# A change to a kernel

A Trainium2 kernel in raw Bass. Each change is traced through the code before it is run; then its result is given, and at the end why.

## The inputs

From the reference program:

~~~python
kernel_name = 'mk_adj_resnorm_d1_adj_r2_537992'
_drawn_inputs = setup_inputs
def setup_inputs(seed: int=0):
    np.random.seed(seed)
    _w = jnp.asarray
    def _rec_inputs():
        import jax
        import jax.numpy as jnp
        _gk = jax.random.key(seed)
        x = -0.0002422 + 1 * jax.random.normal(jax.random.fold_in(_gk, 1), (128, 128, 512), jnp.float32)
        _a = jax.random.bernoulli(jax.random.fold_in(_gk, 2), 0.125, (128, 128, 128))
        adj = _a.astype(jnp.int32)
        return (x, adj)
    x, adj = _rec_inputs()
    def _L0_gnn_setup():
        import jax, jax.numpy as jnp
        import numpy as np
        IN_DIM = 512
        OUT_DIM = 512
        BATCH = 128
        NUM_OBJS = 100
        key = jax.random.key(seed)
        k1, k2, k3, k4, k5 = jax.random.split(key, 5)
        stdv = 1.0 / np.sqrt(OUT_DIM)
        feature = jax.random.normal(k1, (BATCH, NUM_OBJS, IN_DIM), dtype=jnp.float32)
        graph = jax.random.randint(k2, (BATCH, NUM_OBJS, NUM_OBJS), 0, 2, dtype=jnp.int32)
        weight = jax.random.uniform(k3, (IN_DIM, OUT_DIM), dtype=jnp.float32, minval=-stdv, maxval=stdv)
        wq = jax.random.uniform(k4, (IN_DIM, OUT_DIM), dtype=jnp.float32, minval=-stdv, maxval=stdv)
        wk = jax.random.uniform(k5, (IN_DIM, OUT_DIM), dtype=jnp.float32, minval=-stdv, maxval=stdv)
        return {'feature': feature, 'graph': graph, 'weight': weight, 'wq': wq, 'wk': wk}
    _L0_gnn_all = _L0_gnn_setup()
    _L0_gnn_in = {k: v for k, v in _L0_gnn_all.items() if k in ('weight', 'wq', 'wk')}
    del _L0_gnn_all
    return {'x': x, 'adj': adj, 'L0_gnn_weight': _L0_gnn_in['weight'], 'L0_gnn_wq': _L0_gnn_in['wq'], 'L0_gnn_wk': _L0_gnn_in['wk']}
def setup_inputs(seed=0):
    import zlib
    import numpy as np
    out = dict(_drawn_inputs(seed))
    spreads = {}
    factors = {}
    for name, (base, spread) in spreads.items():
        noise = np.random.default_rng([zlib.crc32(name.encode()), seed]).standard_normal(out[name].shape)
        drawn = base * np.exp(spread * noise) if base else spread * noise
        out[name] = jnp.asarray(drawn.astype(out[name].dtype))
    for name, factor in factors.items():
        out[name] = (out[name] * factor).astype(out[name].dtype)
    return out
~~~

## The kernel

This version passes the check below. Parts that the changes do not touch are left out, as marked.

~~~python
from contextlib import ExitStack
import concourse.bass as bass
from concourse import mybir
F32 = mybir.dt.float32
F32R = mybir.dt.float32r
BF16 = mybir.dt.bfloat16
I32 = mybir.dt.int32
ALU = mybir.AluOpType
ACT = mybir.ActivationFunctionType
AX_X = mybir.AxisListType.X
P = 128
BANK = 512
HALF = 256
EPS = 1e-5
WARM_UP = 16
A11, A12, A22, S1, S2, S3, S4 = range(7)
# ... lines 17 to 19 left out
FIRST = 2
A21 = S4
WHOLE = 8
def graph_attention_layernorm(nc, xt, x, adjt, w, wqt, wkt, out):
    pairs = xt.shape[0]
    nodes, d = x.shape[1], x.shape[2]
    chunks = d // P
# ... lines 27 to 31 left out
    with ctx:
        def sb(name, shape, dt=F32, to=ctx):
            return to.enter_context(nc.sbuf_tensor(name, shape, dt))
        def sem(name):
            return ctx.enter_context(nc.semaphore(name))
        m_hi, m_lo = sb("m_hi", [P, 7, 2, HALF], F32R), sb("m_lo", [P, 7, 2, HALF], F32R)
        wy_hi, wy_lo = sb("wy_hi", [P, 4, 2, BANK], F32R), sb("wy_lo", [P, 4, 2, BANK], F32R)
        wr_hi, wr_lo = sb("wr_hi", [P, 3, 2, HALF], F32R), sb("wr_lo", [P, 3, 2, HALF], F32R)
# ... lines 40 to 52 left out
        with ExitStack() as setup:
            wq_hi, wq_lo = sb("wq_hi", [P, chunks, d], F32R, setup), sb("wq_lo", [P, chunks, d], F32R, setup)
            wk_hi, wk_lo = sb("wk_hi", [P, chunks, d], F32R, setup), sb("wk_lo", [P, chunks, d], F32R, setup)
            wqt_raw, wkt_raw = sb("wqt_raw", [P, chunks, d], F32, setup), sb("wkt_raw", [P, chunks, d], F32, setup)
            mt = sb("mt", [P, 4, 2, HALF], F32, setup)
            w_raw = sb("w_raw", [P, chunks, d], F32, setup)
            wt = sb("wt", [P, 4, 2, HALF], F32, setup)
        early_raw = [t[:, :, :].rearrange("p a (b c) -> p (a b) c", b=2) for t in (wqt_raw, wkt_raw)]
        xo_hi = [xo_hi0, sb("xo_hi1", [P, 7, 2, HALF], F32R)]
        xo_lo = [xo_lo0, sb("xo_lo1", [P, 7, 2, HALF], F32R)]
        v_hi = [sb(f"v_hi{s}", [P, 2 * d], F32R) for s in range(2)]
        v_lo = [sb(f"v_lo{s}", [P, 2 * d], F32R) for s in range(2)]
        x_in = [sb(f"x_in{s}", [P, 2, d]) for s in range(2)]
# ... lines 66 to 77 stand in the diff
        attended = bank[6:8]
        m_at = (0, 6)
        m_bank = [bank[m_at[i // 2] + i % 2] for i in range(chunks)]
        first_banks = (y_a, y_b), (v_c, y_c)
        def each_chunk(t, blocks):
            return t[:, blocks, :, :].rearrange("p k c n -> p c k n")
        def block_of(t, h, g):
            return t[:, 2 * h - 2:2 * h, (g - 1) * HALF:g * HALF]
# ... lines 86 to 91 left out
        def raw_of(r, k):
            if isinstance(r, int) and r * 4 + k in (2, 3):
                return early_raw[k % 2]
            return raw[k % 2]
        def each_pair(t):
            return t.rearrange("p (a b) -> p a b" if len(t.shape) == 2 else "p n (a b) -> p n a b", b=P)
# ... lines 98 to 104 stand in the diff
        stored = [sem(f"stored{s}") for s in range(4)]
        m_done, y_done, v_done, attn_done = sem("m_done"), sem("y_done"), sem("v_done"), sem("attn_done")
        half_set, zeros_set = sem("half_set"), sem("zeros_set")
        wqk_hi_done, wqk_split = sem("wqk_hi_done"), sem("wqk_split")
        m_copied, m_hi_done, m_split = sem("m_copied"), sem("m_hi_done"), sem("m_split")
        first_x_hi = [sem(f"first_x_hi{s}") for s in range(2)]
        first_x_lo = [sem(f"first_x_lo{s}") for s in range(2)]
        first_y_done, first_y_hi, first_y_lo = sem("first_y_done"), sem("first_y_hi"), sem("first_y_lo")
        first_v_done, first_v_hi, first_v_lo = sem("first_v_done"), sem("first_v_hi"), sem("first_v_lo")
        mt_done = sem("mt_done")
        wt_done, w_hi_done, wt_hi_done = sem("wt_done"), sem("w_hi_done"), sem("wt_hi_done")
        w_split, wt_split = sem("w_split"), sem("wt_split")
        x_hi_done = [sem(f"x_hi_done{s}") for s in range(2)]
        y_s1, y_c11_hi, y_c11_copied, y_hi_done = sem("y_s1"), sem("y_c11_hi"), sem("y_c11_copied"), sem("y_hi_done")
        v_s1, v_c11_hi, v_rest_hi, alpha_copied = sem("v_s1"), sem("v_c11_hi"), sem("v_rest_hi"), sem("alpha_copied")
        exp_done, p_hi_done, squared, normalised = sem("exp_done"), sem("p_hi_done"), sem("squared"), sem("normalised")
        x_lo_a = [sem(f"x_lo_a{s}") for s in range(2)]
        y_u2, y_u3, y_c22, y_c21, y_c12, y_c11_lo = (
            sem("y_u2"), sem("y_u3"), sem("y_c22"), sem("y_c21"), sem("y_c12"), sem("y_c11_lo"))
        v_u2, v_u3, v_c22, v_c21, v_c12, v_c11_lo, v_rest_lo = (
            sem("v_u2"), sem("v_u3"), sem("v_c22"), sem("v_c21"), sem("v_c12"), sem("v_c11_lo"), sem("v_rest_lo"))
        y_d_second, y_dc21_lo = sem("y_d_second"), sem("y_dc21_lo")
        alpha_added, masked_done, max_done, inv_done, p_lo_done = (
            sem("alpha_added"), sem("masked_done"), sem("max_done"), sem("inv_done"), sem("p_lo_done"))
        residual_done, mean_done, var_done = sem("residual_done"), sem("mean_done"), sem("var_done")
        x_sums = [sem(f"x_sums{s}") for s in range(2)]
        x_lo_s = [sem(f"x_lo_s{s}") for s in range(2)]
        y_d_first, y_lo_done = sem("y_d_first"), sem("y_lo_done")
        kept_done, rstd_done, offset_done = sem("kept_done"), sem("rstd_done"), sem("offset_done")
# ... lines 134 to 136 left out
        def there(r, k):
            return not isinstance(r, int) or 0 <= 4 * r + k < pairs
# ... lines 139 to 142 left out
        def _(sp):
            def load_raw(r, k):
                sp.dma_start(raw_of(r, k)[:, 0:4, :], xt[r * 4 + k, :, :, :]).then_inc(raw_loaded[k % 2], 16)
            def next_raw(r, k):
                sp.wait_ge(x_lo_a[k % 2], (r * 2 + k // 2 - 1) * 2)
                sp.wait_ge(x_lo_s[k % 2], (r * 2 + k // 2 - 1) * 2)
                load_raw(r, k)
            def half(r, k):
                q = r * 4 + k
                if there(r, k + 2):
                    if there(r, k):
                        sp.wait_ge(kept_done, q + 1)
                    sp.dma_start(adj_in[k % 2][:, :, :], adjt[q + 2, :, :, :]).then_inc(adj_loaded[k % 2], 16)
                if k % 2 == 0 and seven(r, k) and there(r, k + 5):
                    next_raw(r, k + 5)
                if there(r, k - 2):
                    sp.wait_ge(normalised, q - 1)
                    s = (k - 2) % 4
                    sp.dma_start(out_q[q - 2, :, :, :], x_in[s][:, :, :]).then_inc(stored[s], 16)
                if there(r, k + 1):
                    s = (k + 1) % 4
                    if there(r, k - 3):
                        sp.wait_ge(stored[s], (r + (k + 1) // 4) * 16)
                    elif q == 1:
                        sp.wait_ge(w_split, W_PARTS)
                        sp.wait_ge(wt_split, WT_PARTS)
                    sp.dma_start(x_in[s][:, :, :], x_q[q + 1, :, :, :]).then_inc(x_loaded[s], 16)
                if k % 2 == 0 and there(r, k) and there(r, k + 6):
                    next_raw(r, k + 6)
            for o in range(chunks):
# ... lines 173 to 191 stand in the diff
            half(-1, 3)
            for k in range(4):
                half(0, k)
            with sp.Fori(1, rounds - 2) as r:
                for k in range(4):
                    half(r, k)
            for k in range(4):
                half(rounds - 2, k)
            for k in range(4):
                half(rounds - 1, k)
            half(rounds, 0)
            for b in range(2):
                sp.wait_ge(normalised, pairs + b)
                sp.dma_start(out_q[pairs - 1, :, b, :], x_in[3][:, b, :]).then_inc(stored[3], 16)
            for s in range(4):
                sp.wait_ge(stored[s], rounds * 16 + (16 if s == 3 else 0))
        @block.tensor
        def _(pe):
            def product(to, left, right, opens):
                (l_hi, l_lo), (r_hi, r_lo) = left, right
                for c in range(2):
                    for n, (lt, rt) in enumerate([(l_hi, r_hi), (l_hi, r_lo), (l_lo, r_hi)]):
                        last = nc.tensor.matmul(to, lt[:, c, :], rt[:, c, :], start=opens and c == n == 0,
                                                stop=c == 1 and n == 2, skip_group_check=not opens)
                return last
            def y_product(k, j, s, to, opens=False):
                cols = slice(j * P, (j + 1) * P)
                return product(to[:, 0:HALF], (m_hi[:, k, :, cols], m_lo[:, k, :, cols]),
                               (xo_hi[s][:, k, :, :], xo_lo[s][:, k, :, :]), opens).then_inc(y_done, 1)
            def v_product(k, slot, s, to, opens=False):
                nodes_of = slice(slot * P, (slot + 1) * P)
                left = xo_hi[s][:, k, :, nodes_of], xo_lo[s][:, k, :, nodes_of]
                if k in (A11, A12, A22, S1):
                    cols = slice(slot * P, slot * P + HALF + P)
# ... lines 226 to 229 left out
            def whole_y(k, j, right, to, opens=False):
                cols = slice(j * P, (j + 1) * P)
# ... lines 232 to 235 left out
            def whole_v(k, beside, slot, to, alpha, opens=False):
                nodes_of = slice(slot * P, (slot + 1) * P)
                left = xo_hi[0][:, k, :, nodes_of], xo_lo[0][:, k, :, nodes_of]
                cols = slice(slot * P, slot * P + HALF + P) if alpha else slice(P, P + HALF)
                return product(to, left, (wy_hi[:, beside, :, cols], wy_lo[:, beside, :, cols]), opens
                               ).then_inc(first_v_done, 1)
            def first_step(j):
                one, other = first_banks[j]
                if j == 0:
                    for pp in range(2):
                        pe.wait_ge(first_x_lo[pp], 2)
                    pe.wait_ge(m_split, M_NTH[A11])
# ... lines 248 to 251 left out
                if j == 0:
                    for pp in range(2):
                        pe.wait_ge(first_x_lo[pp], 3)
                    pe.wait_ge(m_split, M_NTH[A12])
                whole_y(A12, j, 1, one)
                if j == 0:
                    pe.wait_ge(m_split, M_NTH[S4])
                whole_y(S4, j, 1, other)
            def first_half(k):
                u, j, slot = k + 2, k, k
                with_alpha = slice(0, HALF + P)
                left, right = slice(0, HALF), slice(HALF, BANK)
# ... lines 264 to 266 left out
                            pe.wait_ge(first_y_lo, free)
                        pe.wait_ge(m_split, M_NTH[product_of])
                    y_product(product_of, j, 1, to, opens)
                if k == 0:
                    pe.wait_ge(x_lo_a[1], 1)
                else:
# ... lines 273 to 279 stand in the diff
                whole_v(A21, S1, slot, v_c[:, with_alpha], True, opens=True)
                if k == 0:
                    pe.wait_ge(x_lo_s[1], 1)
                else:
                    pe.wait_ge(y_c21, 1)
                y(S2, y_b, 2, opens=True)
                if k == 0:
                    pe.wait_ge(mt_done, 4)
                else:
                    pe.wait_ge(first_v_lo, 3)
                whole_v(A11, S1, slot, v_b[:, left], False, opens=True)
                whole_v(A11, A11, slot, v_a[:, with_alpha], True, opens=True)
                if k == 1:
                    pe.wait_ge(y_c12, 1)
                y(S1, y_c, 4, opens=True)
# ... lines 295 to 300 stand in the diff
                pe.wait_ge(y_s1, k + 1)
                y(A12, y_a, 0)
                whole_v(A12, A22, slot, v_b[:, left], False)
                if k == 1:
                    attend(0, 0)
                pe.wait_ge(y_u3, k + 1)
                y(A22, y_b, 0)
                whole_v(A12, A12, slot, v_a[:, with_alpha], True)
                if k == 0:
                    pe.wait_ge(x_lo_s[1], 2)
# ... lines 311 to 313 left out
            def half(r, k):
                q = r * 4 + k
                u = q + 2
                n, m = q - FIRST, u - FIRST
# ... lines 318 to 321 left out
                has_v, has_y = there(r, k), there(r, k + 2)
                after_v = seven(r, k - 1)
                if has_v:
                    pe.wait_ge(y_c11_lo, n - slot + 2)
                    if slot == 1:
                        pe.wait_ge(y_lo_done, group * 3 + 2)
# ... lines 328 to 334 stand in the diff
                if has_y:
                    if j == 0:
                        pe.wait_ge(x_lo_a[1], next_group * 2 + 1)
                    pe.wait_ge(y_c11_lo, m)
                    y_product(A11, j, s_next, y_a, opens=True)
                if has_v:
                    if after_v:
# ... lines 342 to 347 stand in the diff
                    if j == 0:
                        pe.wait_ge(x_lo_s[1], next_group * 2 + 1)
                    pe.wait_ge(y_c21, m)
                    y_product(S2, j, s_next, y_b, opens=True)
                if has_v:
                    if after_v:
                        pe.wait_ge(v_c12, n)
                    else:
                        pe.wait_ge(wt_split, 2)
# ... lines 357 to 373 left out
                if has_y:
                    if j == 0:
                        pe.wait_ge(x_lo_a[1], next_group * 2 + 2)
# ... lines 377 to 380 left out
                if has_v:
                    if not after_v:
                        pe.wait_ge(wt_split, 3)
# ... lines 384 to 391 left out
                if has_y:
                    if j == 0:
                        pe.wait_ge(x_lo_s[1], next_group * 2 + 2)
                    pe.wait_ge(y_c22, m + 1)
                    y_product(S4, j, s_next, y_c)
            def attend(r, k):
# ... lines 398 to 400 left out
                if seven(r, k):
                    pe.wait_ge(v_c11_lo, q - FIRST + 1)
                    pe.wait_ge(v_rest_lo, q - FIRST + 1)
                else:
                    pe.wait_ge(first_v_lo, 3 * (q + 1))
                if there(r, k - 1):
                    pe.wait_ge(residual_done, q * 2)
                for b in range(2):
                    cols = slice(b * d, (b + 1) * d)
                    terms = [(p_hi, v_hi[s]), (p_hi, v_lo[s]), (p_lo, v_hi[s])]
                    for n, (p, v) in enumerate(terms):
                        last = nc.tensor.matmul(attended[b], p[:, b, :], v[:, cols], start=n == 0, stop=n == 2)
                    last.then_inc(attn_done, 1)
# ... lines 414 to 434 stand in the diff
            for k in range(2):
                first_half(k)
            for k in range(2, 4):
                half(0, k)
            with pe.Fori(1, rounds - 2) as r:
                for k in range(4):
                    half(r, k)
            for k in range(4):
                half(rounds - 2, k)
# ... lines 444 to 447 left out
        def _(act):
            def free_of(r, k, whole, nth):
                q = r * 4 + k
                if seven(r, k - 4):
                    act.wait_ge(v_done, (q - 4 - FIRST) * EACH + NTH[nth])
                elif there(r, k - 4) and whole:
                    act.wait_ge(first_v_done, (q - 4) * WHOLE + whole)
# ... lines 455 to 466 left out
            def x_hi_a2(r, k):
                s, pp = k // 2 % 2, k % 2
                free_of(r, k, WHOLE, A22)
                nc.scalar.copy(xo_hi[s][:, A12:S1, :, pp * P:(pp + 1) * P],
                               raw_of(r, k)[:, 2:4, :].rearrange("p k (c n) -> p k c n", c=2)).then_inc(x_hi_done[pp], 1)
# ... lines 472 to 531 left out
            def exponent(r, k):
# ... lines 533 to 536 left out
                for b in range(2):
                    last = nc.scalar.activation(expd[:, b, :], masked[:, b, :], ACT.Exp, bias=neg_max[:, b:b + 1],
                                                accum_out=row_sum[:, b:b + 1])
                last.then_inc(exp_done, 1)
            def p_high(r, k):
                q = r * 4 + k
                act.wait_ge(inv_done, q + 1)
                if there(r, k - 1):
                    act.wait_ge(attn_done, q * 2)
                for b in range(2):
                    last = nc.scalar.activation(p_hi[:, b, :], expd[:, b, :], ACT.Identity, scale=row_inv[:, b:b + 1])
                last.then_inc(p_hi_done, 1)
            def square(r, k):
# ... lines 550 to 555 left out
                for b in range(2):
                    last = nc.scalar.activation(squares[:, b, :], x_in[s][:, b, :], ACT.Square, bias=neg_mean[t][:, b:b + 1],
                                                accum_out=square_sum[t][:, b:b + 1])
                last.then_inc(squared, 1)
            def normalise(r, k):
                q, s, t = r * 4 + k, k % 4, k % 2
                act.wait_ge(offset_done, q + 1)
                for b in range(2):
                    last = nc.scalar.activation(x_in[s][:, b, :], x_in[s][:, b, :], ACT.Identity,
                                                bias=offset[t][:, b:b + 1], scale=rstd[t][:, b:b + 1])
                last.then_inc(normalised, 1)
            def half(r, k):
                j = k % 2
                if seven(r, k - 1) and there(r, k):
                    v_rest(r, k - 1)
                if there(r, k):
                    v_s1_copy(r, k)
                if j == 0 and there(r, k):
                    y_hi_c12(r, k + 1)
                if there(r, k + 2):
                    y_s1_copy(r, k + 2)
                if there(r, k + 4):
                    x_hi_a11(r, k + 4)
                if there(r, k - 1):
                    exponent(r, k - 1)
                    if not there(r, k):
                        v_rest(r, k - 1)
                if there(r, k):
                    copy_alpha(r, k)
                if there(r, k - 1):
                    p_high(r, k - 1)
                if j == 1 and there(r, k + 1):
                    y_hi_first_slot(r, k + 1)
                if there(r, k - 2):
                    square(r, k - 2)
                if there(r, k + 4):
                    x_hi_s123(r, k + 4)
                if there(r, k):
                    v_c11(r, k)
                if there(r, k + 2):
                    y_c11(r, k + 2)
                if there(r, k - 2):
                    normalise(r, k - 2)
                if there(r, k + 4):
                    x_hi_a2(r, k + 4)
                if j == 1 and there(r, k + 1):
                    y_hi_second_slot(r, k + 1)
                if j == 1 and there(r, k + 2):
                    y_hi_d_c21(r, k + 2)
                if there(r, k + 4):
                    x_hi_s4(r, k + 4)
# ... lines 607 to 617 left out
            def w_hi_pair(places, h):
                nc.scalar.copy(wy_hi[:, places, :, P:P + HALF],
                               w_raw[:, 2 * h - 2:2 * h, :].rearrange("p c (g b) -> p g c b", g=2)).then_inc(w_hi_done, 1)
# ... lines 621 to 625 left out
            def m_hi_sum(k, nth):
                act.wait_ge(mt_done, nth)
                nc.scalar.copy(m_hi[:, k, :, :], mt[:, k - A22, :, :]).then_inc(m_hi_done, 1)
            def first_y(j, n, places):
                act.wait_ge(first_y_done, 4 * j + 3 + n)
                nc.scalar.copy(both_slots(wy_hi[:, places, j, :]),
                               first_banks[j][n].rearrange("p (k a b) -> p k a b", k=2, b=P)).then_inc(first_y_hi, 1)
            def w_t_hi(k):
                nc.scalar.copy(wy_hi[:, k, :, P:P + HALF], wt[:, k - A22, :, :]).then_inc(wt_hi_done, 1)
            def first_v_c22(q):
                act.wait_ge(first_v_done, q * WHOLE + 5)
                nc.scalar.copy(v_hi[q][:, 3 * HALF:2 * d], v_cols(v_c, q)).then_inc(first_v_hi, 1)
            def first_v_c11(q):
                act.wait_ge(first_v_done, q * WHOLE + 7)
                nc.scalar.copy(v_hi[q][:, 0:HALF], v_cols(v_a, q)).then_inc(first_v_hi, 1)
            def first_v_c12_c21(q):
                act.wait_ge(first_v_done, q * WHOLE + 8)
                nc.scalar.copy(v_hi[q][:, HALF:3 * HALF], v_b).then_inc(first_v_hi, 1)
            c11_c21, c12_c22 = slice(A11, S1 + 1, S1 - A11), slice(A12, A22 + 1)
            for o in range(chunks):
                wqk_hi(o)
            for pp in range(2):
                act.wait_ge(raw_loaded[pp], 16)
                first_x(pp, slice(A11, A11 + 1), slice(1, 2))
# ... lines 650 to 688 stand in the diff
            y_s1_copy(0, 3)
# ... lines 690 to 697 stand in the diff
            y_c11(0, 3)
            act.wait_ge(first_v_done, WHOLE + 6)
            w_t_hi(A22)
            first_v_c11(1)
            y_hi_second_slot(0, 2)
            first_v_c12_c21(1)
            x_hi_a2(0, 5)
# ... lines 705 to 730 left out
        def _(dve):
            def low(lo, whole, hi):
                return nc.vector.tensor_tensor(lo, whole, hi.bitcast(F32), ALU.subtract)
            def add(to, one, other):
                return nc.vector.tensor_tensor(to, one, other, ALU.add)
            def x_lo_part(r, k, k0, k1, nth, done):
                s, pp = k // 2 % 2, k % 2
                n = slice(pp * P, (pp + 1) * P)
                dve.wait_ge(x_hi_done[pp], (r * 2 + k // 2 - 1) * 4 + nth)
                low(xo_lo[s][:, k0:k1, :, n], raw_of(r, k)[:, k0 + 1:k1 + 1, :].rearrange("p k (c n) -> p k c n", c=2),
                    xo_hi[s][:, k0:k1, :, n]).then_inc(done[pp], 1)
            def y_u2_add(r, k):
                m, j = r * 4 + k - FIRST, k % 2
                dve.wait_ge(y_s1, m + 1)
                dve.wait_ge(y_done, m * EACH + NTH[S2])
                add(yt[j][:, 1, :], y_b[:, 0:HALF], yt[j][:, 3, :]).then_inc(y_u2, 1)
            def y_u3_c22(r, k):
                m, j = r * 4 + k - FIRST, k % 2
                dve.wait_ge(y_done, m * EACH + NTH[S3])
                add(yt[j][:, 2, :], y_b[:, 0:HALF], yt[j][:, 3, :]).then_inc(y_u3, 1)
                dve.wait_ge(y_u3, m + 1)
                add(yt[j][:, 2, :], y_c[:, 0:HALF], yt[j][:, 2, :]).then_inc(y_c22, 1)
# ... lines 753 to 798 left out
            def keep(b, alpha, t):
                return nc.vector.scalar_tensor_tensor(out=masked[:, b, :], in0=alpha, scalar=0.0, in1=kept[t][:, b, :],
                                                      op0=ALU.max, op1=ALU.mult)
# ... lines 802 to 830 left out
            def p_low(r, k):
                q = r * 4 + k
                dve.wait_ge(p_hi_done, q + 1)
                for b in range(2):
                    last = nc.vector.scalar_tensor_tensor(out=p_lo[:, b, :], in0=expd[:, b, :], scalar=row_inv[:, b:b + 1],
                                                          in1=p_hi[:, b, :].bitcast(F32), op0=ALU.mult, op1=ALU.subtract)
                last.then_inc(p_lo_done, 1)
# ... lines 838 to 852 left out
            def half(r, k):
# ... lines 854 to 856 left out
                    y_c12_add(r, k + 1)
                if there(r, k):
                    v_u2_add(r, k)
                if there(r, k + 2):
                    y_u2_add(r, k + 2)
                if there(r, k - 1):
# ... lines 863 to 872 stand in the diff
                    variance(r, k - 2)
                if there(r, k + 2):
                    y_u3_c22(r, k + 2)
                if there(r, k):
                    mask_first(r, k)
# ... lines 878 to 899 left out
            def wqk_lo(o):
                for n, (lo, whole, hi) in enumerate([(wq_lo, wqt_raw, wq_hi), (wk_lo, wkt_raw, wk_hi)]):
                    dve.wait_ge(wqk_hi_done, 2 * o + n + 1)
                    low(lo[:, o, :], whole[:, o, :], hi[:, o, :]).then_inc(wqk_split, 1)
            def m_sum(k, one, other):
                nc.vector.tensor_tensor(mt[:, k, :, :], one, other, ALU.subtract).then_inc(mt_done, 1)
            def first_x(pp, places, blocks, nth):
                n = slice(pp * P, (pp + 1) * P)
                dve.wait_ge(first_x_hi[pp], nth)
                low(xo_lo[0][:, places, :, n], raw[pp][:, blocks, :].rearrange("p k (c n) -> p k c n", c=2),
                    xo_hi[0][:, places, :, n]).then_inc(first_x_lo[pp], 1)
            def w_lo_pair(places, h):
                dve.wait_ge(w_hi_done, h)
                low(wy_lo[:, places, :, P:P + HALF], w_raw[:, 2 * h - 2:2 * h, :].rearrange("p c (g b) -> p g c b", g=2),
                    wy_hi[:, places, :, P:P + HALF]).then_inc(w_split, 1)
            def m_lo_of(k, whole, nth):
                dve.wait_ge(m_hi_done, nth)
                low(m_lo[:, k, :, :], whole, m_hi[:, k, :, :]).then_inc(m_split, 1)
            def first_y(j, n, places):
                dve.wait_ge(first_y_hi, 2 * j + n + 1)
                low(both_slots(wy_lo[:, places, j, :]), first_banks[j][n].rearrange("p (k a b) -> p k a b", k=2, b=P),
                    both_slots(wy_hi[:, places, j, :])).then_inc(first_y_lo, 1)
# ... lines 922 to 927 stand in the diff
                low(v_lo[q][:, 3 * HALF:2 * d], v_cols(v_c, q), v_hi[q][:, 3 * HALF:2 * d]).then_inc(first_v_lo, 1)
            def first_v_c11(q):
                dve.wait_ge(first_v_hi, 3 * q + 2)
                keep(0, alpha_cols(v_a, q), q).then_inc(masked_done, 1)
                low(v_lo[q][:, 0:HALF], v_cols(v_a, q), v_hi[q][:, 0:HALF]).then_inc(first_v_lo, 1)
# ... lines 933 to 938 stand in the diff
                wqk_lo(o)
            for pp in range(2):
                first_x(pp, slice(A11, A11 + 1), slice(1, 2), 1)
# ... lines 942 to 949 stand in the diff
            m_sum(m_t1, mt[:, m_t3, :, :], m_block(1, 1))
            m_lo_of(A12, m_block(2, 1), 2)
# ... lines 952 to 993 stand in the diff
            residual(0, 0)
# ... lines 995 to 1000 stand in the diff
            for k in range(2, 4):
                half(0, k)
            with dve.Fori(1, rounds - 2) as r:
                for k in range(4):
                    half(r, k)
            for k in range(4):
                half(rounds - 2, k)
            for k in range(4):
                half(rounds - 1, k)
            half(rounds, 0)
# ... lines 1011 to 1015 left out
        def _(pool):
            def low(lo, whole, hi):
                return nc.gpsimd.tensor_tensor(lo, whole, hi.bitcast(F32), ALU.subtract)
            def s1_s3(r, k):
                pp, t = k % 2, raw_of(r, k)
                pool.wait_ge(raw_loaded[pp], (r * 2 + k // 2 + 1) * 16)
                nc.gpsimd.tensor_tensor(t[:, 4, :], t[:, 0, :], t[:, 3, :], ALU.add).then_inc(x_sums[pp], 1)
                nc.gpsimd.tensor_tensor(t[:, 6, :], t[:, 1, :], t[:, 0, :], ALU.subtract).then_inc(x_sums[pp], 1)
            def s2_s4(r, k):
                pp, t = k % 2, raw_of(r, k)
                pool.wait_ge(x_sums[pp], (r * 2 + k // 2 - 1) * 4 + 1)
                nc.gpsimd.tensor_tensor(t[:, 5, :], t[:, 4, :], t[:, 1, :], ALU.subtract).then_inc(x_sums[pp], 1)
                pool.wait_ge(x_sums[pp], (r * 2 + k // 2 - 1) * 4 + 3)
                nc.gpsimd.tensor_tensor(t[:, 7, :], t[:, 2, :], t[:, 5, :], ALU.subtract).then_inc(x_sums[pp], 1)
            def x_lo_part(r, k, k0, k1, nth):
                s, pp = k // 2 % 2, k % 2
                n = slice(pp * P, (pp + 1) * P)
                pool.wait_ge(x_hi_done[pp], (r * 2 + k // 2 - 1) * 4 + nth)
                low(xo_lo[s][:, k0:k1, :, n], raw[pp][:, k0 + 1:k1 + 1, :].rearrange("p k (c n) -> p k c n", c=2),
                    xo_hi[s][:, k0:k1, :, n]).then_inc(x_lo_s[pp], 1)
# ... lines 1036 to 1049 left out
            def edges_here(r, k):
                q, s = r * 4 + k, k % 2
                pool.wait_ge(adj_loaded[s], (r * 2 + k // 2 + 1) * 16)
                if there(r, k - 2):
                    pool.wait_ge(masked_done, q - 1)
            def keep(r, k):
                s = k % 2
                nc.gpsimd.tensor_scalar(kept[s][:, :, :], adj_in[s][:, :, :], 0.0, 0.0, ALU.is_equal, ALU.is_equal
                                        ).then_inc(kept_done, 1)
# ... lines 1059 to 1066 left out
            def half(r, k):
                j = k % 2
                if there(r, k):
                    edges_here(r, k)
                if j == 1 and there(r, k + 1):
                    y_diff(r, k + 1)
                if j == 0 and seven(r, k):
                    y_lo_c12(r, k + 1)
                if there(r, k):
                    keep(r, k)
                if j == 0 and there(r, k - 1) and there(r, k + 3):
                    x_lo_part(r, k + 3, S4, S4 + 1, 4)
                if j == 1 and there(r, k + 1):
                    y_lo_first_slot(r, k + 1)
                if there(r, k - 2):
                    root(r, k - 2)
                if there(r, k + 4):
                    x_lo_part(r, k + 4, S1, S4, 2)
                if there(r, k + 5):
                    s1_s3(r, k + 5)
                if j == 1 and there(r, k + 1):
                    y_lo_second_slot(r, k + 1)
                if there(r, k + 5):
                    s2_s4(r, k + 5)
                if j == 0 and there(r, k + 4):
                    x_lo_part(r, k + 4, S4, S4 + 1, 4)
            nc.gpsimd.memset(minus_half[:, :], -0.5).then_inc(half_set, 1)
            nc.gpsimd.memset(zeros[:, :], 0.0).then_inc(zeros_set, 1)
# ... lines 1095 to 1101 stand in the diff
                                    ).then_inc(wt_done, 1)
            pool.wait_ge(wt_done, 1)
            nc.gpsimd.tensor_tensor(wt[:, 2, :, :], block_of(w_raw, 2, 2), wt[:, 1, :, :], ALU.subtract
                                    ).then_inc(wt_done, 1)
# ... lines 1106 to 1124 stand in the diff
                    half(r, k)
            for k in range(4):
                half(rounds - 2, k)
            for k in range(4):
                half(rounds - 1, k)
            half(rounds, 0)
            for b in range(2):
                one = slice(b, b + 1)
# ... lines 1133 to 1138 left out
def kernel(x, adj, L0_gnn_weight, L0_gnn_wq, L0_gnn_wk):
# ... lines 1140 to 1143 left out
    batch, nodes, d = x.shape
    pairs, chunks = batch // 2, d // P
# ... lines 1146 to 1165 left out
~~~

## The check

Each version is built for the chip and then run in the instruction-level simulator with its race detector on. The run must end, and the outputs must be finite and agree with the reference within bounds. A version can fail by a data race, a semaphore race, a deadlock, NaN or inf, wrong values, a read of memory that it has not written, or a refusal by the build. The simulator fills memory that was never written with NaN and refuses most reads of bytes that still belong to an earlier tile.

## Change 1, to the kernel above

~~~diff
--- before.py
+++ after.py
@@ -66,12 +66,12 @@
         vt = [sb(f"vt{s}", [P, 3, HALF]) for s in range(2)]
         squares = sb("squares", [P, 2, d])
         x_in += [sb(f"x_in{s}", [P, 2, d]) for s in range(2, 4)]
+        p_hi, p_lo = sb("p_hi", [P, 2, nodes], F32R), sb("p_lo", [P, 2, nodes], F32R)
         adj_in = [sb(f"adj_in{s}", [P, 2, nodes], I32) for s in range(2)]
         kept = [sb(f"kept{s}", [P, 2, nodes]) for s in range(2)]
         alpha_part = sb("alpha_part", [P, nodes])
         masked = sb("masked", [P, 2, nodes])
         expd = sb("expd", [P, 2, nodes])
-        p_hi, p_lo = sb("p_hi", [P, 2, nodes], F32R), sb("p_lo", [P, 2, nodes], F32R)
         banks = ctx.enter_context(nc.psum_tensor("banks", [P, 8, BANK], F32))
         bank = [banks[:, i, :] for i in range(8)]
         v_a, v_b, v_c, y_a, y_b, y_c = bank[0:6]
@@ -98,7 +98,7 @@
         def both_slots(t):
             return each_pair(t)[:, ::3, :] if len(t.shape) == 2 else each_pair(t)[:, :, ::3, :]
         wqk_loaded = [sem(f"wqk_loaded{o}") for o in range(chunks)]
-        w_loaded = sem("w_loaded")
+        w_loaded = [sem(f"w_loaded{h}") for h in range(2)]
         raw_loaded = [sem(f"raw_loaded{s}") for s in range(2)]
         adj_loaded = [sem(f"adj_loaded{s}") for s in range(2)]
         x_loaded = [sem(f"x_loaded{s}") for s in range(4)]
@@ -173,19 +173,21 @@
                 sp.dma_start(wqt_raw[:, o, :], wqt[:, o, :]).then_inc(wqk_loaded[o], 16)
                 if o >= 2:
                     sp.dma_start(wkt_raw[:, o, :], wkt[:, o, :]).then_inc(wqk_loaded[o], 16)
+            def load_w(h):
+                sp.dma_start(w_raw[:, 2 * h:2 * h + 2, :], w[:, 2 * h:2 * h + 2, :]).then_inc(w_loaded[h], 16)
             for k in range(2):
                 load_raw(0, k)
-            sp.dma_start(w_raw[:, :, :], w).then_inc(w_loaded, 16)
+            load_w(0)
             sp.wait_ge(wqk_split, 2 * chunks)
             for k in range(2, 4):
                 sp.wait_ge(raw_loaded[k % 2], 16)
                 load_raw(0, k)
+            load_w(1)
+            half(-1, 2)
             for k in range(4, 6):
                 sp.wait_ge(first_x_lo[k % 2], 3)
                 sp.wait_ge(raw_loaded[k % 2], 32)
                 load_raw(0, k)
-            sp.wait_ge(wt_split, 1)
-            half(-1, 2)
             sp.wait_ge(m_split, M_PARTS)
             sp.wait_ge(x_lo_a[1], 2)
             sp.wait_ge(x_lo_s[1], 2)
@@ -273,7 +275,7 @@
                     pe.wait_ge(y_c11_lo, 1)
                 y(A11, y_a, 1, opens=True)
                 if k == 0:
-                    pe.wait_ge(w_split, 2)
+                    pe.wait_ge(w_split, 1)
                     pe.wait_ge(first_y_lo, 3)
                 else:
                     pe.wait_ge(first_v_lo, 1)
@@ -295,6 +297,8 @@
                 whole_v(A21, A11, slot, v_b[:, right], False)
                 pe.wait_ge(y_u2, k + 1)
                 y(S3, y_b, 0)
+                if k == 0:
+                    pe.wait_ge(w_split, 2)
                 whole_v(A22, A22, slot, v_c[:, with_alpha], True)
                 if k == 0:
                     pe.wait_ge(x_lo_a[1], 2)
@@ -328,7 +332,7 @@
                     if after_v:
                         pe.wait_ge(v_c11_lo, n)
                     else:
-                        pe.wait_ge(first_v_lo, 3 * FIRST)
+                        pe.wait_ge(first_v_lo, 3 * FIRST - 1)
                         pe.wait_ge(w_split, W_PARTS)
                         pe.wait_ge(m_split, M_PARTS)
                     v_product(A11, slot, s, v_a, opens=True)
@@ -342,6 +346,7 @@
                         pe.wait_ge(v_c21, n)
                         pe.wait_ge(alpha_added, n)
                     else:
+                        pe.wait_ge(first_v_lo, 3 * FIRST)
                         pe.wait_ge(wt_split, 1)
                     v_product(S2, slot, s, v_b, opens=True)
                 if has_y:
@@ -414,21 +419,26 @@
             pe.wait_ge(zeros_set, 1)
             for _ in range(WARM_UP):
                 nc.tensor.matmul(bank[2], zeros[:, 0:P], zeros[:, :], start=True, stop=True)
-            def m_products(o, i):
-                c = slice(i * P, (i + 1) * P)
-                for n, (a, b) in enumerate([(wq_hi, wk_hi), (wq_hi, wk_lo), (wq_lo, wk_hi)]):
-                    last = nc.tensor.matmul(m_bank[i], a[:, o, c], b[:, o, :], start=o == n == 0,
-                                            stop=o == chunks - 1 and n == 2)
-                return last
+            def m_product(a, b, o, i, first=False, last=False):
+                return nc.tensor.matmul(m_bank[i], a[:, o, i * P:(i + 1) * P], b[:, o, :], start=first, stop=last)
             for o in range(2):
+                pe.wait_ge(wqk_hi_done, 2 * (o + 1))
+                for i in range(chunks):
+                    m_product(wq_hi, wk_hi, o, i, first=o == 0)
                 pe.wait_ge(wqk_split, 2 * (o + 1))
                 for i in range(chunks):
-                    m_products(o, i)
+                    m_product(wq_lo, wk_hi, o, i)
+                    m_product(wq_hi, wk_lo, o, i)
             for i in range(chunks):
                 for o in range(2, chunks):
                     if i == 0:
+                        pe.wait_ge(wqk_hi_done, 2 * (o + 1))
+                    m_product(wq_hi, wk_hi, o, i)
+                for o in range(2, chunks):
+                    if i == 0:
                         pe.wait_ge(wqk_split, 2 * (o + 1))
-                    last = m_products(o, i)
+                    m_product(wq_lo, wk_hi, o, i)
+                    last = m_product(wq_hi, wk_lo, o, i, last=o == chunks - 1)
                 last.then_inc(m_done, 1)
             for j in range(2):
                 first_step(j)
@@ -650,39 +660,40 @@
                 first_x(pp, slice(A21, A21 + 1), slice(0, 1))
             for pp in range(2):
                 first_x(pp, slice(A12, A22 + 1), slice(2, 4))
-            act.wait_ge(w_loaded, 16)
-            w_hi_pair(slice(A11, S1 + 1, S1 - A11), 1)
-            w_hi_pair(slice(A12, A22 + 1), 2)
             act.wait_ge(m_done, 2)
             nc.scalar.copy(mt[:, S3 - A22, :, :], m_block(1, 2)).then_inc(m_copied, 1)
             m_hi_pair(slice(A11, S3 + 1, S3 - A11), 1)
             m_hi_pair(slice(A12, S4 + 1, S4 - A12), 2)
-            m_hi_sum(S1, 1)
+            act.wait_ge(w_loaded[0], 16)
+            w_hi_pair(slice(A11, S1 + 1, S1 - A11), 1)
             x_hi_a11(0, 2)
             x_hi_a11(0, 3)
+            m_hi_sum(S1, 1)
             m_hi_sum(S2, 2)
             first_y(0, 0, c11_c21)
             x_hi_s123(0, 2)
             first_y(0, 1, c12_c22)
             x_hi_s123(0, 3)
+            act.wait_ge(w_loaded[1], 16)
+            w_hi_pair(slice(A12, A22 + 1), 2)
             m_hi_sum(A22, 3)
-            x_hi_a2(0, 2)
             act.wait_ge(first_y_done, 6)
             m_hi_sum(S3, 4)
             first_y(1, 0, c11_c21)
+            x_hi_a2(0, 2)
+            first_y(1, 1, c12_c22)
             x_hi_a2(0, 3)
-            first_y(1, 1, c12_c22)
             y_s1_copy(0, 2)
             x_hi_s4(0, 2)
             x_hi_s4(0, 3)
-            act.wait_ge(wt_done, 4)
-            nc.scalar.copy(wr_hi[:, 0:2, :, :], wt[:, 2:4, :, :]).then_inc(wt_hi_done, 1)
             x_hi_a11(0, 4)
             x_hi_s123(0, 4)
             first_v_c22(0)
             y_c11(0, 2)
+            act.wait_ge(wt_done, 4)
+            nc.scalar.copy(wr_hi[:, 0:2, :, :], wt[:, 2:4, :, :]).then_inc(wt_hi_done, 1)
+            first_v_c11(0)
             nc.scalar.copy(wr_hi[:, S4 - S2, :, :], block_of(w_raw, 2, 2)).then_inc(w_hi_done, 1)
-            first_v_c11(0)
             first_v_c12_c21(0)
             x_hi_a2(0, 4)
             x_hi_s4(0, 4)
@@ -690,8 +701,8 @@
             exponent(0, 0)
             act.wait_ge(first_v_done, WHOLE + 2)
             w_t_hi(S1)
+            p_high(0, 0)
             x_hi_a11(0, 5)
-            p_high(0, 0)
             y_hi_first_slot(0, 2)
             x_hi_s123(0, 5)
             first_v_c22(1)
@@ -863,10 +874,10 @@
                     divide(r, k - 1)
                 if seven(r, k - 1):
                     v_rest_low(r, k - 1)
+                if there(r, k - 1):
+                    p_low(r, k - 1)
                 if there(r, k + 4):
                     x_lo_part(r, k + 4, A11, A12, 1, x_lo_a)
-                if there(r, k - 1):
-                    p_low(r, k - 1)
                 if there(r, k):
                     v_u3_c22(r, k)
                 if there(r, k - 2):
@@ -922,6 +933,8 @@
             def first_v_c22(q):
                 dve.wait_ge(first_v_hi, 3 * q + 1)
                 dve.wait_ge(kept_done, q + 1)
+                dve.wait_ge(x_lo_s[q], 2)
+                dve.wait_ge(x_lo_a[q], 2)
                 if q == 1:
                     dve.wait_ge(exp_done, 1)
                 keep(1, alpha_cols(v_c, q), q)
@@ -933,6 +946,11 @@
             def first_v_c12_c21(q):
                 dve.wait_ge(first_v_hi, 3 * q + 3)
                 low(v_lo[q][:, HALF:3 * HALF], v_b, v_hi[q][:, HALF:3 * HALF]).then_inc(first_v_lo, 1)
+            w_cols = slice(P, P + HALF)
+            def w_t_lo(lo, t0, t1, hi, nth):
+                dve.wait_ge(wt_hi_done, nth)
+                whole = wt[:, t0, :, :] if t1 == t0 + 1 else wt[:, t0:t1, :, :]
+                low(lo, whole, hi).then_inc(wt_split, 1)
             c11_c21, c12_c22 = slice(A11, S1 + 1, S1 - A11), slice(A12, A22 + 1)
             m_t4, m_t1, m_t2, m_t3 = range(4)
             for o in range(chunks):
@@ -942,8 +960,6 @@
                 first_x(pp, slice(A21, A21 + 1), slice(0, 1), 2)
             for pp in range(2):
                 first_x(pp, slice(A12, A22 + 1), slice(2, 4), 3)
-            w_lo_pair(slice(A11, S1 + 1, S1 - A11), 1)
-            w_lo_pair(slice(A12, A22 + 1), 2)
             m_lo_of(A11, m_block(1, 1), 1)
             m_lo_of(S3, m_block(1, 2), 1)
             dve.wait_ge(m_copied, 1)
@@ -952,42 +968,46 @@
             m_lo_of(S4, m_block(2, 2), 2)
             dve.wait_ge(mt_done, 1)
             m_sum(m_t2, m_block(2, 2), mt[:, m_t1, :, :])
-            m_lo_of(S1, mt[:, m_t1, :, :], 3)
+            w_lo_pair(slice(A11, S1 + 1, S1 - A11), 1)
             dve.wait_ge(mt_done, 2)
             m_sum(m_t4, m_block(2, 1), mt[:, m_t2, :, :])
             m_sum(m_t3, m_block(2, 2), mt[:, m_t3, :, :])
+            first_y(0, 0, c11_c21)
             m_lo_of(S2, mt[:, m_t2, :, :], 4)
-            first_y(0, 0, c11_c21)
+            first_y(0, 1, c12_c22)
             x_lo_part(0, 2, A11, A12, 1, x_lo_a)
             x_lo_part(0, 3, A11, A12, 1, x_lo_a)
-            first_y(0, 1, c12_c22)
             x_lo_part(0, 2, S1, S4, 2, x_lo_s)
             x_lo_part(0, 3, S1, S4, 2, x_lo_s)
             first_y(1, 0, c11_c21)
+            m_lo_of(S1, mt[:, m_t1, :, :], 3)
+            first_y(1, 1, c12_c22)
             m_lo_of(S3, mt[:, m_t3, :, :], 6)
-            first_y(1, 1, c12_c22)
+            y_u2_add(0, 2)
+            w_lo_pair(slice(A12, A22 + 1), 2)
             x_lo_part(0, 2, A12, S1, 3, x_lo_a)
             x_lo_part(0, 3, A12, S1, 3, x_lo_a)
-            y_u2_add(0, 2)
             m_lo_of(A22, mt[:, m_t4, :, :], 5)
+            y_u3_c22(0, 2)
             x_lo_part(0, 2, S4, S4 + 1, 4, x_lo_s)
             x_lo_part(0, 3, S4, S4 + 1, 4, x_lo_s)
-            y_u3_c22(0, 2)
             first_v_c22(0)
             y_c11_low(0, 2)
             x_lo_part(0, 4, A11, A12, 1, x_lo_a)
             y_c21_add(0, 2)
             first_v_c11(0)
-            dve.wait_ge(w_hi_done, 3)
-            low(wr_lo[:, S4 - S2, :, :], block_of(w_raw, 2, 2), wr_hi[:, S4 - S2, :, :]).then_inc(w_split, 1)
+            w_t_lo(wr_lo[:, 0:2, :, :], 2, 4, wr_hi[:, 0:2, :, :], 1)
             first_v_c12_c21(0)
             row_max(0, 0)
             y_c12_add(0, 2)
-            x_lo_part(0, 4, A12, S1, 3, x_lo_a)
+            dve.wait_ge(w_hi_done, 3)
+            low(wr_lo[:, S4 - S2, :, :], block_of(w_raw, 2, 2), wr_hi[:, S4 - S2, :, :]).then_inc(w_split, 1)
             y_u2_add(0, 3)
             divide(0, 0)
+            x_lo_part(0, 4, A12, S1, 3, x_lo_a)
+            p_low(0, 0)
+            w_t_lo(wy_lo[:, S1, :, w_cols], 1, 2, wy_hi[:, S1, :, w_cols], 2)
             x_lo_part(0, 5, A11, A12, 1, x_lo_a)
-            p_low(0, 0)
             y_u3_c22(0, 3)
             first_v_c22(1)
             y_c11_low(0, 3)
@@ -995,6 +1015,7 @@
             y_c21_add(0, 3)
             y_diff(0, 3)
             first_v_c11(1)
+            w_t_lo(wy_lo[:, A22, :, w_cols], 0, 1, wy_hi[:, A22, :, w_cols], 3)
             first_v_c12_c21(1)
             y_lo_d_c21(0, 3)
             x_lo_part(0, 5, A12, S1, 3, x_lo_a)
@@ -1095,7 +1116,14 @@
             for k in range(2, 4):
                 s1_s3(0, k)
                 s2_s4(0, k)
-            pool.wait_ge(w_loaded, 16)
+            s1_s3(0, 4)
+            s2_s4(0, 4)
+            edges_here(0, 0)
+            keep(0, 0)
+            pool.wait_ge(half_set, 1)
+            pool.wait_ge(first_y_done, WHOLE)
+            for h in range(2):
+                pool.wait_ge(w_loaded[h], 16)
             nc.gpsimd.tensor_tensor(wt[:, 1, :, :], block_of(w_raw, 1, 2), block_of(w_raw, 1, 1), ALU.subtract
                                     ).then_inc(wt_done, 1)
             nc.gpsimd.tensor_tensor(wt[:, 3, :, :], block_of(w_raw, 2, 2), block_of(w_raw, 1, 2), ALU.subtract
@@ -1106,19 +1134,11 @@
             pool.wait_ge(wt_done, 3)
             nc.gpsimd.tensor_tensor(wt[:, 0, :, :], block_of(w_raw, 2, 1), wt[:, 2, :, :], ALU.subtract
                                     ).then_inc(wt_done, 1)
-            s1_s3(0, 4)
-            s2_s4(0, 4)
-            pool.wait_ge(half_set, 1)
-            pool.wait_ge(wt_hi_done, 1)
-            low(wr_lo[:, 0:2, :, :], wt[:, 2:4, :, :], wr_hi[:, 0:2, :, :]).then_inc(wt_split, 1)
-            half(0, 0)
-            cols = slice(P, P + HALF)
-            for k, nth in ((S1, 2), (A22, 3)):
-                if k == A22:
-                    half(0, 1)
-                pool.wait_ge(wt_hi_done, nth)
-                low(wy_lo[:, k, :, cols], wt[:, k - A22, :, :], wy_hi[:, k, :, cols]).then_inc(wt_split, 1)
-            for k in range(2, 4):
+            x_lo_part(0, 4, S1, S4, 2)
+            s1_s3(0, 5)
+            s2_s4(0, 5)
+            x_lo_part(0, 4, S4, S4 + 1, 4)
+            for k in range(1, 4):
                 half(0, k)
             with pool.Fori(1, rounds - 2) as r:
                 for k in range(4):
~~~

### Trace

1. Hunks in order.
 - SBUF: `p_hi`, `p_lo` are allocated before `adj_in`.
 - `w_loaded` becomes two semaphores.
 - SP: w is loaded in halves and `half(-1, 2)` comes earlier; the wait on `wt_split` 1 goes.
 - PE `first_half`: `w_split` 1, then 2 before `whole_v(A22, ...)`.
 - PE `half`: `first_v_lo` 5 before v_a, 6 before v_b.
 - PE M products: hi·hi first, after `wqk_hi_done`.
 - ACT start-up: w, m, x and wt copies are reordered.
 - DVE `half`: `p_low` precedes `x_lo_part`.
 - DVE `first_v_c22`: new waits on `x_lo_s[q]`, `x_lo_a[q]`.
 - DVE start-up: reordered, with `w_t_lo` taken over from Pool.
 - Pool: edges and keep of pair 0 come early, wt sums later, and `half(0, 0)` is inlined.

2. SBUF offsets, in KiB from the start of `setup`. wq_hi 0-8, wq_lo 8-16, wk_hi 16-24, wk_lo 24-32, wqt_raw 32-40, wkt_raw 40-48, mt 48-56, w_raw 56-64, wt 64-72. Afterwards xo_hi1 0-14, xo_lo1 14-28, v_hi 28-36, v_lo 36-44, x_in0/1 44-52, vt 52-58, squares 58-62, x_in2/3 62-70. The old adj_in sat at 70-72, over wt[3]; p_hi and p_lo (1 KiB each) now do. adj_in starts at 72, past every setup tensor. This makes the removed `wt_split` wait unnecessary for `half(-1, 2)`. The total is unchanged.

3. Can `p_high(0, 0)` overwrite wt[3] too soon? Its readers are the ACT copy to `wr_hi[:, 0:2]` and DVE `w_t_lo(..., 2, 4, ..., 1)`. DVE's `w_t_lo` waits for `wt_hi_done` 1, which ACT's copy raises. `p_high` has `act.wait_ge(inv_done, q + 1)`, and DVE's `divide(0, 0)` follows `w_t_lo` in DVE's FIFO. Pool's writes end before `wt_done` 4. p_lo is written by DVE after `p_hi_done`. Closed.

4. w halves. `w_hi_pair(..., 1)` reads chunks 0:2 after `w_loaded[0]`; pair 2 reads 2:4 after `w_loaded[1]`; Pool waits for both. DVE reads follow `w_hi_done` 1, 2, 3. PE's first two uses beside S1 and A11 need only pair 1. `whole_v(A22, A22, ...)` needs pair 2, and `w_split` 2 stands just before it; the A12 products follow. Closed.

5. M products. For o=0,1, `wqk_hi_done` 2 and 4 precede hi·hi, `wqk_split` 2 and 4 precede the mixed terms. For i=0, 6 and 8 on each cover o=2,3. Bank i starts once, at o=0 hi·hi, and stops at o=3 `wq_hi`·`wk_lo`; all three terms occur for each o. The four groups use four different banks, 0, 1, 6, 7. `last.then_inc(m_done, 1)` follows the last product. Closed.

6. `m_lo_of` order is now A11, S3 place, A12, S4, S2, S1, S3, A22. The `M_NTH` constants are left out. If S1=5 and S2=6, as the earlier order gives, PE's `y(S2)` waits for 6, which includes both, and `y(S1)` comes later. The fifth and sixth lows both precede `first_y(1, 1)`, so neither wait needs a later PE product. `m_hi_done` arguments 3, 4, 5, 6 still match ACT's S1, S2, A22, S3.

7. v banks. `first_v_lo` counts c22(0), c11(0), c12(0), c22(1), c11(1), c12(1). Five frees v_a; v_b needs 6, waited for before `v_product(S2, ..., v_b)`. No v_b write stands between in the printed text. Closed.

8. The wt lows. ACT raises `wt_hi_done` for wr, S1, A22; DVE waits for 1, 2, 3 in that order, and all `wt_split` increments are DVE's. S1's high copy waits for `first_v_done` 10, the second A-pair's last S1 use. DVE has by then issued the first three `first_v_lo` and `y_c21_add(0, 2)`, which PE needs to reach it. `p_low(0, 0)` needs ACT's `p_high`, which needs `divide`, already earlier. The A22 low needs PE count 14 and is placed after the second `first_v_c11`, which itself waits for a later ACT copy. No cycle.

9. Pool. `edges_here(0, 0)` needs adj from SP, issued before SP waits for `first_x_lo`. `s1_s3(0, 4)` waits for 48 on `raw_loaded[0]`; loads 0, 2, 4 give 48. `first_y_done` 8 needs no Pool work after that point. The inlined tail is exactly old `half(0, 0)`: S1:S4, sums of 5, S4; then `range(1, 4)`. `x_hi_done[0]` 8 needs `first_v_done` up to 8, whose DVE part precedes DVE's wait for `kept_done` 1, already given.

10. DVE start-up. `y_u3_c22(0, 2)` precedes the S4 lows. PE's S3 product waits for `y_u2`, not S4, so it can finish. PE waits for `w_split` 2 and `x_lo_a[1]` 2 only after issuing it; both were issued by DVE before `y_u3_c22`. Closed.

11. `first_v_c22(0)` writes v_lo0's last KiB, 39-40, which is block 7 of wqt_raw, read by DVE's S4 low for pair 2. The earlier self-wait on `y_u3` stood between; the new `dve.wait_ge(x_lo_s[q], 2)` replaces it. DVE raises `x_lo_s[0]` for S1 and S4, but Pool's `x_lo_part(0, 4, S1, S4, 2)` raises it too. Can Pool's increment meet the 2? Pool needs `x_hi_done[0]` 6, from `x_hi_s123(0, 4)`, which follows `x_hi_a11(0, 4)`. The count in that function's `free_of` is left out. If it is the last A11 use, 3, nothing orders the S4 low before Pool's increment. Pool must also finish the four wt sums first, a delay and not an order.

12. Consequence of step 11. The DVE wait stands behind both DVE increments in one strict FIFO, so the overwritten bytes are read by an older instruction on the same engine. For q=1, PE's wait `x_lo_s[1]` 2 precedes the release of pair 5's copy, so that one is exact. `x_lo_a` is raised by DVE only. The remaining exposure is a semaphore ambiguity on q=0 that depends on hidden counts; a stale-data failure does not follow from it.

13. `p_low` ahead of `x_lo_part(k+4)` in the loop: ACT's `x_hi_a11(k+4)` already precedes `p_high`, and `p_high` needs `divide` and `attn_done` of the previous pair. Neither needs the low of pair k+4. Closed.

14. Weighing. Aliases, counts and queue order close at the printed lines. The riskiest new access is the wait `x_lo_s[0]` ≥ 2 guarding v_lo0; its own-engine position puts the read ahead of the write in DVE's queue, while a semaphore race is the leading alternative. The forecast is a pass with moderate confidence.

Verdict before the run: it passes the check (chance of passing: 62 in 100).

### Result

The version failed with a semaphore race.

~~~text
SemaphoreRace: DVE (I-3278) waits for semaphore $186 x_lo_s0 >= 2, which can be met by Pool (I-4323) (incremented it to 2) and also by DVE (I-3272) (incremented it to 3): on hardware the wait may pass after either.
~~~

## Trying a fix

Step 11 found this: I-3278 is `first_v_c22(0)`'s `x_lo_s[0]` wait for 2; Pool's I-4323 makes that 2, DVE's S4 low I-3272 makes 3. Pool must first wait for DVE's two increments; step 11's `x_lo_s[1]` reasoning clears the `q == 1` copy.

~~~diff
--- before.py
+++ after.py
@@ -1135,4 +1135,5 @@
             nc.gpsimd.tensor_tensor(wt[:, 0, :, :], block_of(w_raw, 2, 1), wt[:, 2, :, :], ALU.subtract
                                     ).then_inc(wt_done, 1)
+            pool.wait_ge(x_lo_s[0], 2)
             x_lo_part(0, 4, S1, S4, 2)
             s1_s3(0, 5)
~~~

Before Pool's first increment only DVE's two pair-2 lows can meet the new wait, so Pool's 3 and 4 are ordered after what I-3278 counts. No count or address changes. Those lows need the pair-2 sums and PE's S3 product, and Pool's wt sums already stand before the wait, so no cycle is visible. The remaining risk is a second race among the reordered start-up lines, hidden by this one. Chance of passing: 82 in 100.

The patched version passed the check.

The run confirms that one Pool wait closes the reported race and that start-up still ends with right values; it was not run on a chip. The patch cures the fault. It gives up the freedom of Pool's pair-4 low, and of the pair-5 sums behind it, to overlap DVE's S4 low. `first_v_c22(1)` needed no new wait: `x_hi_s123(0, 5)` already follows `act.wait_ge(first_v_done, WHOLE + 2)`. The reasoning on `x_lo_s[1]` that the try credits to step 11 stands in step 12.

## Why change 1 failed

The rule is the race detector's: among increments of 1, as here, an increment that a wait does not count must be ordered after that wait or after the increments it does count. Before the change, DVE's own wait on `y_u3`, which only DVE raises, stood between the S4 low and the `v_lo[0]` write.

Both accesses to those bytes are DVE instructions in one FIFO, older read and younger write. The Trainium skill's VectorE page shows stale data for a same-engine read after a write, which is the opposite case, so harm on a chip is unclear (not run).

The trace in hindsight. Step 12 went wrong. Step 11 had asked "Can Pool's increment meet the 2?" and found only "a delay and not an order" in the wt sums. Step 12 then let the order of reads and writes in DVE's queue excuse the count, and called it "a semaphore ambiguity". The check lists a semaphore race as a failure in itself, whether or not bytes go stale.

Step 14 repeated the error: it named a semaphore race as the leading alternative, yet let the own-engine position carry the forecast to a pass. The printed code shows no certain order, but it could not settle the point, because the `free_of` counts of ACT's pair-4 copies are left out. The printed Pool lines before its low wait on `first_y_done`, `w_loaded` and `wt_done`, among others. None of these is a wait for DVE's S4 low of pair 2. PE's wait for `x_lo_s[1]` 2 does come after that low, since DVE raises it later in its queue, but it stands only before the eighth `first_v_done` of pair 0. An ACT copy that waits for a smaller count is not ordered by it. The message shows that no such order reached Pool's increment, so the open question of step 11 should have kept the forecast from a pass.

Step 12's remark that q = 1 is covered by PE's wait on `x_lo_s[1]` holds. ACT passes `first_v_done` 10 before `x_hi_s123(0, 5)`, and PE reaches 10 in `first_half(1)`, after its wait for 2 in `first_half(0)`. The patched version adds no wait for q = 1 and passed.

To carry over. When a change adds a wait on a semaphore that two engines increment, list every increment that could bring it to that value. For each one that the wait is not meant to count, find what orders it after that wait or after the increments that the wait does count. The order of reads and writes on the waiting engine does not answer the semaphore check.
